# A change to a kernel

A Trainium2 kernel in raw Bass. Each change is traced through the code before it is run; then its result is given, and at the end why.

## The inputs

From the reference program:

~~~python
kernel_name = 'mk_flamingo_gated_d1_seqx_r8_66e871'
~~~

The reference program's inputs, by name, type and shape:

~~~text
x: float32 [8, 256, 128]
ctx_1024: float32 [8, 64, 128]
g_xattn: float32 [1]
g_ffn: float32 [1]
L0_xattn_Wq: float32 [128, 128]
L0_xattn_bq: float32 [128]
L0_xattn_Wk: float32 [128, 128]
L0_xattn_bk: float32 [128]
L0_xattn_Wv: float32 [128, 128]
L0_xattn_bv: float32 [128]
L0_xattn_Wo: float32 [128, 128]
L0_xattn_bo: float32 [128]
L0_ffn_w_router: float32 [128, 8]
L0_ffn_w1: float32 [8, 128, 512]
L0_ffn_b1: float32 [8, 512]
L0_ffn_w2: float32 [8, 512, 128]
L0_ffn_b2: float32 [8, 128]
~~~

## The kernel

This version passes the check below. Parts that the changes do not touch are left out, as marked.

~~~python
import concourse.bass as bass
import numpy as np
from concourse import mybir
from contextlib import ExitStack
F32 = mybir.dt.float32
BF16 = mybir.dt.bfloat16
I32 = mybir.dt.int32
U32 = mybir.dt.uint32
ALU = mybir.AluOpType
ACT = mybir.ActivationFunctionType
AX = mybir.AxisListType
P = 128
B, S, D = 8, 256, 128
N = 64
HEADS = 16
HD = D // HEADS
TOPK = 32
E_N = 8
F = 512
FC = F // P
TILES = B * S // P
PAIRS = HEADS // 2
VW = 2 * HD + 2
SCALE = float(HD) ** -0.5
NEG = -3.0e38
DROP = -float(2 ** 100)
HN = N // 2
HALF = TOPK // 2
# ... lines 29 to 31 left out
CHUNKS = 2
CT = TILES // CHUNKS
UNITS = CT + E_N - 1
RINGS = (4, 6)
PLACES = (range(0, 4), range(4, 10))
TURN_FIRST = 1
WW = 2 * F + FC + D
# ... lines 39 to 46 left out
FIRST_UNITS = 10
TILE_UNITS = 2 * (TILES - FIRST_UNITS)
def build(nc, t):
    ctx = ExitStack()
    with ctx:
        def sb(name, shape, dt=F32):
            return ctx.enter_context(nc.sbuf_tensor(name, shape, dt))
        def ps(name, shape):
            return ctx.enter_context(nc.psum_tensor(name, shape, F32))
# ... lines 56 to 66 left out
        ones_col = sb("ones_col", [P, 1])
        removed_weight = sb("removed_weight", [P, 1])
# ... lines 69 to 78 left out
        bq = sb("bq", [P, 1])
# ... lines 80 to 85 left out
        kb = sb("kb", [P, B, HEADS, N])
        vb = sb("vb", [P, B, PAIRS, VW])
        stats = sb("stats", [P, 2, 6])
        mv = sb("mv", [P, 2, 2])
        rstd = sb("rstd", [P, 2, 3])
        xn = sb("xn", [P, 2, D])
        xn_t = sb("xn_t", [P, 2, P])
        q_t = sb("q_t", [P, 2, P])
        s_sb = sb("s_sb", [P, 2, HEADS, N])
        hi = sb("hi", [P, HEADS, HN])
        pairs = sb("pairs", [P, 2, 2 * HEADS, HN])
        rest = sb("rest", [P, 2 * HEADS, HN])
        ranks = sb("ranks", [P, 2 * HEADS, HALF])
        cross = sb("cross", [P, HEADS, HALF])
        limit = sb("limit", [P, HEADS])
        row_max = sb("row_max", [P, 2, HEADS])
        z_sb = sb("z_sb", [P, 2, PAIRS, P])
        drop = sb("drop", [P, 2, HEADS, N], BF16)
        top_mark = sb("top_mark", [P, 2 * HEADS, HN], BF16)
        count = sb("count", [P, 3])
# ... lines 106 to 110 left out
        p_t = sb("p_t", [P, PAIRS, P])
        rden = sb("rden", [P, HEADS])
        cn = sb("cn", [P, D])
        c_t = sb("c_t", [P, P])
# ... lines 115 to 118 left out
        xn2 = sb("xn2", [P, 2, D])
        xn2_all = sb("xn2_all", [P, TILES, D])
# ... lines 121 to 124 left out
        dl = sb("dl", [P, 8])
        el = sb("el", [P, 8])
        esum = sb("esum", [P, 1])
        share = sb("share", [P, 1])
        share_all = sb("share_all", [P, TILES])
        chosen = sb("chosen", [P, TILES, E_N], BF16)
        before = sb("before", [P, P], BF16)
# ... lines 132 to 140 left out
        slot = sb("slot", [P, CHUNKS, CT], U32)
        past = sb("past", [1, UNITS, E_N])
        expert_f = sb("expert_f", [1, UNITS])
        expert = sb("expert", [1, CHUNKS, UNITS], I32)
        zeros = sb("zeros", [P, D])
        w_ring = sb("w_ring", [P, sum(RINGS), WW])
        xs_ring = sb("xs_ring", [P, sum(RINGS), D])
        xs_t = sb("xs_t", [P, 2, P])
        h_t = sb("h_t", [P, 2, FC, P])
# ... lines 150 to 158 stand in the diff
        ps_total = ps_front[:, 384 + CT * E_N:384 + (CT + 1) * E_N]
        ps_att = ps("ps_att", [P, 512])
        ps_pv = ps_att[:, 0:PAIRS * VW].rearrange("p (j v) -> p j v", v=VW)
        ps_c = ps_x2 = ps_att[:, 144:272]
        ps_o = ps_att[:, 272:400]
        ps_l = ps_att[:, 400:408]
        ps_count = ps_att[0:1, 408:410]
        x_first, x_rest = sem("x_first"), sem("x_rest")
        w_q, w_kv, w_v, w_late, w_moe, consts_in = sem("w_q"), sem("w_kv"), sem("w_v"), sem("w_late"), sem("w_moe"), sem("consts_in")
        consts_set, gate_ready = sem("consts_set"), sem("gate_ready")
        k_mm, k_ready, kb_zero, kb_ready = sem("k_mm"), sem("k_ready"), sem("kb_zero"), sem("kb_ready")
        v_mm, vb_zero, v_ready = sem("v_mm"), sem("vb_zero"), sem("v_ready")
        st1_raw, st1, var1, rsq1, r1 = sem("st1_raw"), sem("st1"), sem("var1"), sem("rsq1"), sem("r1")
        xn_ready, xt_mm, xt_ready, q_mm, q_ready = sem("xn_ready"), sem("xt_mm"), sem("xt_ready"), sem("q_mm"), sem("q_ready")
        s_mm, s_ready = sem("s_mm"), sem("s_ready")
        paired, max_ready, negated = sem("paired"), sem("max_ready"), sem("negated")
        found, marked, penalised, removed = sem("found"), sem("marked"), sem("penalised"), sem("removed")
        crossed, limit_ready, drop_ready, z_ready = sem("crossed"), sem("limit_ready"), sem("drop_ready"), sem("z_ready")
        count_mm, count_read, drop_ok = sem("count_mm"), sem("count_read"), sem("drop_ok")
        drop_id_set, p_mm, pt_ready = sem("drop_id_set"), sem("p_mm"), sem("pt_ready")
        pv_mm, rden_ready, cn_ready, c_mm, ct_ready, o_mm = sem("pv_mm"), sem("rden_ready"), sem("cn_ready"), sem("c_mm"), sem("ct_ready"), sem("o_mm")
        x1_ready = sem("x1_ready")
        st2_raw, st2, var2, rsq2, r2 = sem("st2_raw"), sem("st2"), sem("var2"), sem("rsq2"), sem("r2")
        xn2_kept = sem("xn2_kept")
        xn2_ready, x2_mm, x2_ready, l_mm = sem("xn2_ready"), sem("x2_mm"), sem("x2_ready"), sem("l_mm")
        top_ready, dl_ready, el_ready, idx_ready = sem("top_ready"), sem("dl_ready"), sem("el_ready"), sem("idx_ready")
# ... lines 185 to 190 left out
        xs_mm, xs_ready, h_mm, h_ready, y_mm, y_ready = (sem("xs_mm"), sem("xs_ready"), sem("h_mm"), sem("h_ready"),
                                                        sem("y_mm"), sem("y_ready"))
        out_ready, stored = sem("out_ready"), sem("stored")
        y_out = [sem(f"y_out{ch}") for ch in range(CHUNKS)]
        y_in = [[sem(f"y_in{ch}_{tt}") for tt in range(CT)] for ch in range(CHUNKS)]
        block = ctx.enter_context(nc.Block())
        class Unit:
            def __init__(self, chunk, turn, r, even=0):
                self.chunk, self.slot, self.uses = chunk, PLACES[chunk][r], turn + 1
# ... lines 200 to 205 stand in the diff
            def go(eng):
                def peeled(k):
                    j = 2 * (k - FIRST_UNITS)
                    js = range(j, j + 2) if FIRST_UNITS <= k < TILES else ()
                    step_of(k, k % 2, k, k // 2, [unit(0, j) for j in js])
                k = first
                for a, b in LOOPS:
                    for k in range(k, min(a, last)):
# ... lines 214 to 220 left out
                for k in range(k, last):
                    peeled(k)
            return go
        def units_after(eng, rows, hidden, out):
            first = [unit(0, j) for j in range(TILE_UNITS, UNITS)] + [unit(1, j) for j in range(TURN_FIRST)]
            last = [unit(1, j) for j in range(TURN_FIRST + 2 * RINGS[1], UNITS)]
# ... lines 227 to 244 left out
        def has(k, lag):
            return k is None or 0 <= k - lag < TILES
        def later(k, lag, n):
            return k is None or k - lag >= n
        @block.sync
        def _(sp):
            sp.dma_start(x_all[:, 0:2, :], t["x"][:, 0:2, :]).then_inc(x_first, 16)
            sp.dma_start(const[:], t["const"]).then_inc(consts_in, 16)
            sp.dma_start(wq[:], t["wq"]).then_inc(w_q, 16)
            sp.dma_start(bq[:], t["bq"]).then_inc(w_q, 16)
            sp.wait_ge(k_ready, 1)
            sp.dma_start(x_all[:, 2:TILES, :], t["x"][:, 2:TILES, :]).then_inc(x_rest, 16)
            sp.wait_ge(zeros_set, 1)
            sp.wait_ge(s_ready, 1)
            for ch in range(CHUNKS):
                sp.dma_start(t["xs"][ch].rearrange("(j p) d -> p j d", p=P),
                             zeros[:].unsqueeze(1).to_broadcast([P, UNITS, D])).then_inc(cleared, 16)
# ... lines 262 to 303 left out
            sp.wait_ge(stored, 16 * TILES // 2)
        @block.gpsimd
        def _(pool):
# ... lines 307 to 309 left out
            nc.gpsimd.memset(ones_col[:], 1.0).then_inc(consts_set, 1)
            nc.gpsimd.memset(ones_bf[:], 1.0).then_inc(consts_set, 1)
            nc.gpsimd.memset(lowest[:], NEG).then_inc(consts_set, 1)
            nc.gpsimd.memset(removed_weight[:], DROPPED / REMOVED).then_inc(consts_set, 1)
# ... lines 314 to 321 left out
            def rsqrt(st_sem, var_sem, rsq_sem, r_sem, mv_, r_, n):
                pool.wait_ge(st_sem, n + 1)
                pool.nop(nofuse=True)
                nc.gpsimd.tensor_scalar(r_[:, 2:3], mv_[:, 1:2], EPS, None, ALU.add).then_inc(var_sem, 1)
                pool.wait_ge(var_sem, n + 1)
                nc.gpsimd.tensor_tensor(r_[:, 0:1], r_[:, 2:3], half_neg[:], ALU.pow).then_inc(rsq_sem, 1)
                pool.wait_ge(rsq_sem, n + 1)
                pool.nop(nofuse=True)
                nc.gpsimd.tensor_scalar(r_[:, 1:2], mv_[:, 0:1], r_[:, 0:1], -1.0, ALU.mult, ALU.mult).then_inc(r_sem, 1)
            def spread_keys(b):
                nc.gpsimd.tensor_tensor(kb[:, b, :, :], k_t[:, b, :].unsqueeze(1).to_broadcast([P, HEADS, N]),
                                        head_mask.unsqueeze(2).to_broadcast([P, HEADS, N]),
                                        ALU.mult).then_inc(kb_ready, 1)
            def scatter(ch, tiles):
                pool.wait_ge(cleared, 16 * CHUNKS)
                pool.wait_ge(slot_ready, ch + 1)
                pool.wait_ge(xn2_kept, CT * (ch + 1))
                for tt in tiles:
                    nc.gpsimd.indirect_dma_start(
                        t["xs"][ch], bass.IndirectOffsetOnAxis(slot[:, ch, tt:tt + 1], 0),
                        xn2_all[:, ch * CT + tt, :], None).then_inc(scattered, 16)
            def gather(ch):
                pool.wait_ge(y_out[ch], 16 * UNITS)
                for tt in range(CT):
                    nc.gpsimd.indirect_dma_start(
                        y_back[:, ch, tt, :], None, t["ys"][ch],
                        bass.IndirectOffsetOnAxis(slot[:, ch, tt:tt + 1], 0)).then_inc(y_in[ch][tt], 16)
            def take_out(k, par, side):
                rows = slice(side * HEADS, side * HEADS + HEADS)
                pool.wait_ge(marked, 2 * k + 1 + side)
                pool.nop(nofuse=True)
                nc.gpsimd.tensor_tensor(rest[:, rows, :], top_mark[:, rows, :], lowest[:].unsqueeze(2).to_broadcast([P, HEADS, HN]),
                                        ALU.mult).then_inc(penalised, 1)
                pool.wait_ge(penalised, 2 * k + 1 + side)
                nc.gpsimd.tensor_tensor(rest[:, rows, :], rest[:, rows, :], pairs[:, par, rows, :], ALU.add).then_inc(removed, 1)
            def step(k, par, kk, half, units):
# ... lines 358 to 363 stand in the diff
                        pool.wait_ge(p_mm, k - 1)
                    nc.gpsimd.tensor_tensor(z_sb[:, par].rearrange("p j (h n) -> p (j h) n", h=2), s_sb[:, par],
                                            row_max[:, par].unsqueeze(2).to_broadcast([P, HEADS, N]),
                                            ALU.subtract).then_inc(z_ready, 1)
                if has(kk, 2):
# ... lines 369 to 383 stand in the diff
                    scatter(0, range(CT // 2, CT))
            run(step, -2, TILES + 2)(pool)
            scatter(1, range(CT))
            gather(0)
            gather(1)
        @block.scalar
        def _(act):
# ... lines 391 to 393 left out
            act.dma_start(ctx_twice[:], t["ctx"].unsqueeze(2).to_broadcast([P, B, 2, N])).then_inc(w_v, 16)
# ... lines 395 to 400 left out
            for free_two in (xs_ready, h_ready, y_ready):
                act.sem_inc(free_two, 2)
            def norm(xin, r_, out, r_sem, n, out_sem):
                act.wait_ge(r_sem, n + 1)
                nc.scalar.activation(out, xin, ACT.Identity, scale=r_[:, 0:1], bias=r_[:, 1:2]).then_inc(out_sem, 1)
            def unit_rows(u):
                act.wait_ge(xs_mm, u.n + 1)
                act.wait_ge(h_mm, u.n + 1)
                nc.scalar.activation(xs_t[:, u.par, :], ps_xs, ACT.Copy).then_inc(xs_ready, 1)
            def unit_hidden(u):
# ... lines 411 to 422 stand in the diff
                sel, att, rou = has(kk, 0), has(kk, 1), has(kk, 2)
                u = units or [None, None]
                if u[0]:
                    unit_rows(u[0])
                if rou:
                    if later(kk, 2, 1):
                        act.wait_ge(xn2_kept, k - 2)
                    norm(x1_all[:, bass.ds(k - 2, 1), :], rstd2, xn2[:, par, :], r2, k - 2, xn2_ready)
# ... lines 431 to 441 stand in the diff
                    act.wait_ge(dl_ready, k - 1)
                    nc.scalar.activation(el[:], dl[:], ACT.Exp, accum_out=esum[:]).then_inc(el_ready, 1)
                if u[1]:
                    unit_rows(u[1])
                if att:
                    act.wait_ge(c_mm, k)
                    if later(kk, 1, 1):
                        act.wait_ge(o_mm, k - 1)
# ... lines 450 to 461 stand in the diff
                    norm(x_all[:, bass.ds(k + 2, 1), :], rstd[:, par, :], xn[:, par, :], r1, k + 2, xn_ready)
                if kk == -2:
# ... lines 464 to 490 stand in the diff
                    for hh in range(2):
                        rows = slice(64 * hh, 64 * hh + 64)
                        src = ps_p[rows, :, :].rearrange("p b (j h d) -> p b j h d", h=2, d=HD)[:, :, :, hh, :]
                        nc.scalar.activation(vb[rows, :, :, hh * HD:hh * HD + HD], src, ACT.Copy).then_inc(v_ready, 1)
                    act.wait_ge(w_late, 64)
                    nc.scalar.activation(tg[:], gates[:], ACT.Tanh).then_inc(gate_ready, 1)
            run(step, -2, TILES + 2)(act)
            units_after(act, unit_rows, unit_hidden, unit_out)
        @block.vector
        def _(dve):
            def find(k, par, r, side):
                src = rest[:] if r else pairs[:, par]
                for g in range(side * HEADS, side * HEADS + HEADS):
                    last = nc.vector.max(ranks[:, g, 8 * r:8 * r + 8], src[:, g, :])
                last.then_inc(found, 1)
            def mark(k, par, side):
                rows = slice(side * HEADS, side * HEADS + HEADS)
                dve.wait_ge(found, 4 * k + 1 + side)
                if side == 0 and later(k if type(k) is int else None, 0, 1):
                    dve.wait_ge(count_mm, k)
                nc.vector.scalar_tensor_tensor(top_mark[:, rows, :], pairs[:, par, rows, :], 0.0,
                                               ranks[:, rows, 7:8].to_broadcast([P, HEADS, HN]),
                                               ALU.add, ALU.is_ge, accum_out=count[:, side:side + 1]).then_inc(marked, 1)
# ... lines 514 to 526 left out
            def check_ties(k, par, kk):
                if not has(kk, 1):
                    return
                nxt = (par + 1) % 2
# ... lines 531 to 535 left out
                dve.sem_inc(drop_ok, 1)
            def dispatch(ch):
                p0 = PLANS * ch + 1
                dve.wait_ge(rank_mm, ch + 1)
                nc.vector.tensor_tensor(full[:], ps_total.unsqueeze(2).to_broadcast([P, E_N, CT]),
                                        edges.unsqueeze(1).to_broadcast([P, E_N, CT]), ALU.is_gt).then_inc(plan, 1)
                dve.wait_ge(plan, p0)
                nc.vector.tensor_reduce(n_units[:], full[:], AX.X, ALU.add).then_inc(plan, 1)
                dve.wait_ge(plan, p0 + 1)
                nc.vector.tensor_tensor(upto[:], n_units[:].unsqueeze(1).to_broadcast([P, E_N, E_N]),
                                        upto_mask.rearrange("p (a b) -> p a b", b=E_N), ALU.mult).then_inc(plan, 1)
                dve.wait_ge(plan, p0 + 2)
                nc.vector.tensor_reduce(last_unit[:], upto[:], AX.X, ALU.add).then_inc(plan, 1)
                dve.wait_ge(plan, p0 + 3)
                nc.vector.tensor_tensor(first_unit[:], last_unit[:], n_units[:], ALU.subtract).then_inc(plan, 1)
                dve.wait_ge(plan, p0 + 4)
                nc.vector.scalar_tensor_tensor(place[:], first_unit[:].unsqueeze(1).to_broadcast([P, CT, E_N]), float(P),
                                               ps_rank, ALU.mult, ALU.add).then_inc(plan, 1)
                dve.wait_ge(plan, PLANS * ch + PLACED)
                nc.vector.tensor_tensor(place_own[:], place[:], chosen[:, ch * CT:ch * CT + CT, :], ALU.mult).then_inc(plan, 1)
                dve.wait_ge(plan, p0 + 6)
                nc.vector.tensor_reduce(slot_f[:], place_own[:], AX.X, ALU.add).then_inc(plan, 1)
                nc.vector.tensor_tensor(past[:], last_unit[0:1, :].unsqueeze(1).to_broadcast([1, UNITS, E_N]),
                                        unit_no[0:1, :].unsqueeze(2).to_broadcast([1, UNITS, E_N]), ALU.is_le).then_inc(plan, 1)
                dve.wait_ge(plan, p0 + 7)
                nc.vector.tensor_copy(slot[:, ch, :], slot_f[:]).then_inc(slot_ready, 1)
                dve.wait_ge(plan, p0 + 8)
                nc.vector.tensor_reduce(expert_f[:], past[:], AX.X, ALU.add).then_inc(plan, 1)
                dve.wait_ge(plan, p0 + 9)
                nc.vector.tensor_scalar(expert[:, ch, :], expert_f[:], float(E_N - 1), None, ALU.min).then_inc(expert_ready, 1)
            def combine(ch):
                for tt in range(CT):
                    tile = ch * CT + tt
                    dve.wait_ge(y_in[ch][tt], 16)
                    nc.vector.scalar_tensor_tensor(y_back[:, ch, tt, :], y_back[:, ch, tt, :], share_all[:, tile:tile + 1],
                                                   x1_all[:, tile, :], ALU.mult, ALU.add).then_inc(out_ready, 1)
            def step(k, par, kk, half, units):
                nxt = (par + 1) % 2
                sel, att, rou, fr, nx = has(kk, 0), has(kk, 1), has(kk, 2), has(kk, -2), has(kk, -1)
                if sel:
                    dve.wait_ge(paired, 2 * k + 2)
# ... lines 577 to 579 left out
                if sel:
                    mark(k, par, 0)
                    dve.wait_ge(negated, k + 1)
# ... lines 583 to 590 left out
                if rou:
                    dve.wait_ge(top_ready, k - 1)
                    nc.vector.tensor_scalar(dl[:], top8[:], top8[:, 0:1], None, ALU.subtract).then_inc(dl_ready, 1)
                    nc.vector.max_index(idx8[:], top8[:], ps_l).then_inc(idx_ready, 1)
                if fr:
# ... lines 596 to 599 left out
                    if later(kk, -2, 2):
                        dve.wait_ge(r1, k + 1)
                    nc.vector.bn_stats(stats[:, par, :], x_all[:, bass.ds(k + 2, 1), :].rearrange("p a d -> p (a d)")
                                       ).then_inc(st1_raw, 1)
                if rou:
                    dve.wait_ge(idx_ready, k - 1)
                    nc.vector.tensor_copy(idxf[:], idx8[:, 0:1]).then_inc(idxf_ready, 1)
                if fr:
                    dve.wait_ge(st1_raw, k + 3)
                    dve.nop(nofuse=True)
                    nc.vector.bn_aggr(mv[:, par, :], stats[:, par, :]).then_inc(st1, 1)
                if rou:
                    dve.wait_ge(idxf_ready, k - 1)
                    nc.vector.tensor_scalar(chosen[:, bass.ds(k - 2, 1), :].rearrange("p a e -> p (a e)"), iota8, idxf[:],
                                            None, ALU.is_equal).then_inc(chosen_ready, 1)
                if sel:
                    dve.wait_ge(removed, 2 * k + 1)
                    dve.nop(nofuse=True)
                    find(k, par, 1, 0)
# ... lines 619 to 628 stand in the diff
                                            ).then_inc(share_ready, 1)
                if att:
                    dve.wait_ge(rden_ready, k)
                    nc.vector.tensor_tensor(cn[:].rearrange("p (j h d) -> p j h d", h=2, d=HD),
                                            ps_pv[:, :, 0:2 * HD].rearrange("p j (h d) -> p j h d", h=2),
                                            rden[:].rearrange("p (j h) -> p j h", h=2).unsqueeze(3).to_broadcast([P, PAIRS, 2, HD]),
# ... lines 635 to 651 stand in the diff
                        dve.wait_ge(gate_ready, 1)
                    x1 = x1_all[:, bass.ds(k - 1, 1), :].rearrange("p a d -> p (a d)")
# ... lines 654 to 688 stand in the diff
                    nc.vector.tensor_copy(before[:], const[:, C_BEFORE:C_BEFORE + P]).then_inc(before_set, 1)
            ties = ctx.enter_context(dve.register("ties"))
            run(step, -2, TILES + 2)(dve)
            dve.wait_ge(chosen_ready, TILES)
            dispatch(1)
            dve.wait_ge(share_ready, TILES)
# ... lines 695 to 697 left out
        def _(pe):
            def unit_rows(u, fronts):
                pe.wait_ge(xs_in[u.slot], u.uses * 16)
                pe.wait_ge(xs_ready, u.n + 2)
                pe.wait_ge(q_ready, fronts)
# ... lines 703 to 718 stand in the diff
                nc.tensor.matmul(y, ones_row[:], w_ring[0:1, u.slot, 2 * F + FC:WW], start=False, stop=True).then_inc(y_mm, 1)
            def rank(ch):
                pe.wait_ge(chosen_ready, CT * (ch + 1))
                pe.wait_ge(before_set, 1)
                pe.wait_ge(q_ready, min(CT * (ch + 1) + 3, TILES))
                pe.wait_ge(xs_ready, 2 + ch * TILE_UNITS)
                own = chosen[:, ch * CT:ch * CT + CT, :]
                nc.tensor.matmul(ps_rank, before[:], own, start=True, stop=False)
                for tt in range(CT - 1):
                    left = CT - 1 - tt
                    nc.tensor.matmul(ps_rank[:, tt + 1:CT, :], ones_bf[:],
                                     own[:, tt:tt + 1, :].to_broadcast([P, left, E_N]), start=False, stop=(left == 1))
                for tt in range(CT):
                    last = nc.tensor.matmul(ps_total, ones_bf[:], own[:, tt, :], start=(tt == 0), stop=(tt == CT - 1))
                last.then_inc(rank_mm, 1)
            def step(k, par, kk, half, units):
                nxt = (par + 1) % 2
                att, rou = has(kk, 1), has(kk, 2)
# ... lines 737 to 748 stand in the diff
                    pe.wait_ge(drop_ok, k)
# ... lines 750 to 756 stand in the diff
                                                drop_id[:], start=False, stop=True)
                    last.then_inc(p_mm, 1)
                if u[0]:
                    unit_hidden(u[0])
                if u[1]:
                    unit_rows(u[1], fronts)
                if att:
                    pe.wait_ge(pt_ready, k)
                    if later(kk, 1, 1):
                        pe.wait_ge(idx_ready, k - 1)
                    for j in range(PAIRS):
                        last = nc.tensor.matmul(ps_pv[:, j, :], p_t[:, j, :],
                                                vb[:, bass.ds(att_batch, 1), j, :].rearrange("p a v -> p (a v)"),
                                                start=True, stop=True)
                    last.then_inc(pv_mm, 1)
                if kk == CT + 1:
                    rank(0)
                if u[1]:
                    unit_hidden(u[1])
# ... lines 776 to 793 stand in the diff
                        pe.wait_ge(w_late, 64)
                    nc.tensor.matmul(ps_o, c_t[:], wo[:], start=True, stop=False)
# ... lines 796 to 806 stand in the diff
                        pe.wait_ge(q_ready, k + 2)
                    if units:
                        pe.wait_ge(xs_ready, units[-1].n + 3)
# ... lines 810 to 826 stand in the diff
                    last.then_inc(v_mm, 1)
            pe.sem_inc(h_mm, 2)
            pe.sem_inc(y_mm, 2)
            pe.wait_ge(w_kv, 48)
            nc.tensor.matmul(ps_s[:, 0:8, :], wk[:], ctx_t[:], start=True, stop=True).then_inc(k_mm, 1)
            pe.wait_ge(consts_in, 16)
            run(step, -2, TILES + 2)(pe)
            rank(1)
            pe.wait_ge(plan, PLANS + PLACED)
            units_after(pe, lambda u: unit_rows(u, TILES), unit_hidden, unit_out)
# ... lines 837 to 880 left out
~~~

## The check

Each version is built for the chip and then run in the instruction-level simulator with its race detector on. The run must end, and the outputs must be finite and agree with the reference within bounds. A version can fail by a data race, a semaphore race, a deadlock, NaN or inf, wrong values, a read of memory that it has not written, or a refusal by the build. The simulator fills memory that was never written with NaN and refuses most reads of bytes that still belong to an earlier tile.

## Change 1, to the kernel above

~~~diff
--- before.py
+++ after.py
@@ -150,9 +150,9 @@
         y_all = sb("y_all", [P, 2 * UNITS, D])
         y_back = x_all[:].rearrange("p (c t) d -> p c t d", c=CHUNKS)
         ps_s = ps("ps_s", [P, HEADS, N])
-        ps_p = ps_s[:].rearrange("p (j h) n -> p j (h n)", h=2)
-        ps_h = [ps(f"ps_h{i}", [P, FC, P]) for i in range(2)]
-        ps_y = [ps(f"ps_y{i}", [P, 512])[:, 0:D] for i in range(2)]
+        ps_p = ps("ps_p", [P, PAIRS, P])
+        ps_h = [ps("ps_h", [P, FC, P]), ps_s[:, 0:HEADS // 2, :].rearrange("p (c q) n -> p c (q n)", c=FC)]
+        ps_y = [ps("ps_y", [P, 512])[:, 0:D], ps_p[:, 0, :]]
         ps_front = ps("ps_front", [P, 512])
         ps_xt, ps_q, ps_xs = ps_front[:, 0:128], ps_front[:, 128:256], ps_front[:, 256:384]
         ps_rank = ps_front[:, 384:384 + CT * E_N].rearrange("p (t e) -> p t e", e=E_N)
@@ -200,6 +200,8 @@
                 self.j = turn * RINGS[chunk] + r
                 self.n = self.j + chunk * UNITS
                 self.par = even if type(turn) is not int else self.n % 2
+                beside_tiles = chunk == 0 and (type(turn) is not int or self.n < TILE_UNITS)
+                self.bank, self.back = (0, 1) if beside_tiles else (self.par, 2)
         def unit(chunk, j):
             return Unit(chunk, j // RINGS[chunk], j % RINGS[chunk])
         def run(step_of, first, last):
@@ -358,6 +360,15 @@
                 if has(kk, 0):
                     take_out(k, par, 0)
                     take_out(k, par, 1)
+                if kk == CT + 1:
+                    scatter(0, range(CT // 2))
+                if has(kk, -2):
+                    rsqrt(st1, var1, rsq1, r1, mv[:, par, :], rstd[:, par, :], k + 2)
+                if kk is not None:
+                    if kk == -2:
+                        pool.wait_ge(k_ready, 1)
+                    for b in range(2 * kk + 3, min(2 * kk + 5, B)) if kk > -2 else (0,):
+                        spread_keys(b)
                 if has(kk, 0):
                     pool.wait_ge(max_ready, k + 1)
                     if later(kk, 0, 2):
@@ -369,15 +380,6 @@
                     pool.wait_ge(xn2_ready, k - 1)
                     nc.gpsimd.tensor_copy(xn2_all[:, bass.ds(k - 2, 1), :].rearrange("p a d -> p (a d)"), xn2[:, par, :]
                                           ).then_inc(xn2_kept, 1)
-                if kk == CT + 1:
-                    scatter(0, range(CT // 2))
-                if has(kk, -2):
-                    rsqrt(st1, var1, rsq1, r1, mv[:, par, :], rstd[:, par, :], k + 2)
-                if kk is not None:
-                    if kk == -2:
-                        pool.wait_ge(k_ready, 1)
-                    for b in range(2 * kk + 3, min(2 * kk + 5, B)) if kk > -2 else (0,):
-                        spread_keys(b)
                 if has(kk, 1):
                     rsqrt(st2, var2, rsq2, r2, mv2[:], rstd2[:], k - 1)
                 if kk == CT + 1:
@@ -411,12 +413,12 @@
                 act.wait_ge(h_mm, u.n + 3)
                 act.wait_ge(y_mm, u.n + 1)
                 for c in range(FC):
-                    last = nc.scalar.activation(h_t[:, u.par, c, :], ps_h[u.par][:, c, :], ACT.Relu,
+                    last = nc.scalar.activation(h_t[:, u.par, c, :], ps_h[u.bank][:, c, :], ACT.Relu,
                                                 bias=w_ring[:, u.slot, 2 * F + c:2 * F + c + 1])
                 last.then_inc(h_ready, 1)
             def unit_out(u):
                 act.wait_ge(y_mm, u.n + 3)
-                nc.scalar.activation(y_all[:, bass.ds(u.n, 1), :].rearrange("p a d -> p (a d)"), ps_y[u.par], ACT.Copy
+                nc.scalar.activation(y_all[:, bass.ds(u.n, 1), :].rearrange("p a d -> p (a d)"), ps_y[u.bank], ACT.Copy
                                      ).then_inc(y_ready, 1)
             def step(k, par, kk, half, units):
                 nxt = (par + 1) % 2
@@ -431,11 +433,17 @@
                 if rou:
                     act.wait_ge(x2_mm, k - 1)
                     nc.scalar.activation(xn2_t[:], ps_x2, ACT.Copy).then_inc(x2_ready, 1)
+                if has(kk, -1):
+                    act.wait_ge(s_mm, k + 2)
+                    if later(kk, -1, 2):
+                        act.wait_ge(z_ready, k)
+                        act.wait_ge(drop_ok, k)
+                    nc.scalar.activation(s_sb[:, nxt], ps_s[:], ACT.Copy).then_inc(s_ready, 1)
                 if att:
                     act.wait_ge(p_mm, k)
                     if later(kk, 1, 1):
                         act.wait_ge(pv_mm, k - 1)
-                    nc.scalar.activation(p_t[:], ps_p, ACT.Exp, scale=SCALE).then_inc(pt_ready, 1)
+                    nc.scalar.activation(p_t[:], ps_p[:], ACT.Exp, scale=SCALE).then_inc(pt_ready, 1)
                 if u[0]:
                     unit_hidden(u[0])
                 if rou:
@@ -450,12 +458,6 @@
                     nc.scalar.activation(c_t[:], ps_c, ACT.Copy).then_inc(ct_ready, 1)
                 if u[1]:
                     unit_hidden(u[1])
-                if has(kk, -1):
-                    act.wait_ge(s_mm, k + 2)
-                    if later(kk, -1, 2):
-                        act.wait_ge(z_ready, k)
-                        act.wait_ge(drop_ok, k)
-                    nc.scalar.activation(s_sb[:, nxt], ps_s[:], ACT.Copy).then_inc(s_ready, 1)
                 if u[0]:
                     unit_out(u[0])
                 if has(kk, -2):
@@ -464,27 +466,27 @@
                     act.wait_ge(w_kv, 48)
                     act.wait_ge(k_mm, 1)
                     nc.scalar.activation(k_t[:], ps_s[:, 0:8, :], ACT.Identity, bias=bk[:]).then_inc(k_ready, 1)
+                if has(kk, -2):
+                    act.wait_ge(xt_mm, k + 3)
+                    nc.scalar.activation(xn_t[:, par, :], ps_xt, ACT.Copy).then_inc(xt_ready, 1)
+                if has(kk, -2):
+                    if kk == -2:
+                        act.wait_ge(w_q, 32)
+                    act.wait_ge(q_mm, k + 3)
+                    nc.scalar.activation(q_t[:, par, :], ps_q, ACT.Identity, bias=bq[:]).then_inc(q_ready, 1)
+                if has(kk, -1):
+                    act.wait_ge(paired, 2 * k + 3)
+                    if later(kk, -1, 2):
+                        act.wait_ge(removed, 2 * k)
+                    nc.scalar.activation(pairs[:, nxt, HEADS:2 * HEADS, :], hi[:], ACT.Copy, scale=-1.0).then_inc(negated, 1)
                 if sel:
                     act.wait_ge(count_mm, k + 1)
                     if later(kk, 0, 1):
                         act.wait_ge(drop_ok, k)
                     nc.scalar.activation(count_sq[:], ps_count, ACT.Square, bias=less_dropped[:], accum_out=count_off[:]
                                          ).then_inc(count_read, 1)
-                if has(kk, -2):
-                    act.wait_ge(xt_mm, k + 3)
-                    nc.scalar.activation(xn_t[:, par, :], ps_xt, ACT.Copy).then_inc(xt_ready, 1)
-                if has(kk, -1):
-                    act.wait_ge(paired, 2 * k + 3)
-                    if later(kk, -1, 2):
-                        act.wait_ge(removed, 2 * k)
-                    nc.scalar.activation(pairs[:, nxt, HEADS:2 * HEADS, :], hi[:], ACT.Copy, scale=-1.0).then_inc(negated, 1)
                 if u[1]:
                     unit_out(u[1])
-                if has(kk, -2):
-                    if kk == -2:
-                        act.wait_ge(w_q, 32)
-                    act.wait_ge(q_mm, k + 3)
-                    nc.scalar.activation(q_t[:, par, :], ps_q, ACT.Identity, bias=bq[:]).then_inc(q_ready, 1)
                 if kk == -1:
                     act.wait_ge(v_mm, 1)
                     act.wait_ge(vb_zero, 3)
@@ -619,10 +621,29 @@
                 if rou:
                     dve.wait_ge(el_ready, k - 1)
                     nc.vector.reciprocal(share[:], esum[:]).then_inc(share_a, 1)
+                if sel:
+                    dve.wait_ge(removed, 2 * k + 2)
+                    dve.nop(nofuse=True)
+                    find(k, par, 1, 1)
+                if nx:
+                    low, high = s_sb[:, nxt, :, 0:HN], s_sb[:, nxt, :, HN:N]
+                    dve.wait_ge(s_ready, k + 2)
+                    if later(kk, -1, 1):
+                        dve.wait_ge(negated, k + 1)
+                    nc.vector.tensor_tensor(hi[:], low, high, ALU.max).then_inc(paired, 1)
+                if sel:
+                    dve.wait_ge(found, 4 * k + 4)
+                    nc.vector.scalar_tensor_tensor(cross[:], ranks[:, HEADS:2 * HEADS, :], -1.0, ranks[:, 0:HEADS, :],
+                                                   ALU.mult, ALU.min).then_inc(crossed, 1)
+                if nx:
+                    nc.vector.tensor_tensor(pairs[:, nxt, 0:HEADS, :], low, high, ALU.min).then_inc(paired, 1)
                 if att:
                     dve.wait_ge(pv_mm, k)
                     den = ps_pv[:, :, 2 * HD:VW]
                     nc.vector.reciprocal(rden[:].rearrange("p (j h) -> p j h", h=2), den).then_inc(rden_ready, 1)
+                if sel:
+                    dve.wait_ge(crossed, k + 1)
+                    nc.vector.tensor_reduce(limit[:], cross[:], AX.X, ALU.max).then_inc(limit_ready, 1)
                 if rou:
                     dve.wait_ge(share_a, k - 1)
                     nc.vector.tensor_scalar(share_all[:, bass.ds(k - 2, 1)], share[:], tg[:, 1:2], None, ALU.mult
@@ -635,17 +656,18 @@
                                             ALU.mult).then_inc(cn_ready, 1)
                 if kk == CT + 1:
                     dispatch(0)
+                if nx:
+                    dve.wait_ge(paired, 2 * k + 3)
+                    if later(kk, -1, 2):
+                        dve.wait_ge(z_ready, k)
+                    nc.vector.tensor_reduce(row_max[:, nxt], hi[:], AX.X, ALU.max).then_inc(max_ready, 1)
                 if sel:
-                    dve.wait_ge(removed, 2 * k + 2)
-                    dve.nop(nofuse=True)
-                    find(k, par, 1, 1)
-                if sel:
-                    dve.wait_ge(found, 4 * k + 4)
-                    nc.vector.scalar_tensor_tensor(cross[:], ranks[:, HEADS:2 * HEADS, :], -1.0, ranks[:, 0:HEADS, :],
-                                                   ALU.mult, ALU.min).then_inc(crossed, 1)
-                if sel:
-                    dve.wait_ge(crossed, k + 1)
-                    nc.vector.tensor_reduce(limit[:], cross[:], AX.X, ALU.max).then_inc(limit_ready, 1)
+                    dve.wait_ge(limit_ready, k + 1)
+                    if later(kk, 0, 2):
+                        dve.wait_ge(p_mm, k - 1)
+                    nc.vector.scalar_tensor_tensor(drop[:, par], s_sb[:, par], 0.0,
+                                                   limit[:].unsqueeze(2).to_broadcast([P, HEADS, N]),
+                                                   ALU.add, ALU.is_le, accum_out=count[:, 2:3]).then_inc(drop_ready, 1)
                 if att:
                     dve.wait_ge(o_mm, k)
                     if kk == 1:
@@ -654,35 +676,16 @@
                     nc.vector.scalar_tensor_tensor(x1, ps_o, tg[:, 0:1],
                                                    x_all[:, bass.ds(k - 1, 1), :].rearrange("p a d -> p (a d)"),
                                                    ALU.mult, ALU.add).then_inc(x1_ready, 1)
-                if sel:
-                    dve.wait_ge(limit_ready, k + 1)
-                    if later(kk, 0, 2):
-                        dve.wait_ge(p_mm, k - 1)
-                    nc.vector.scalar_tensor_tensor(drop[:, par], s_sb[:, par], 0.0,
-                                                   limit[:].unsqueeze(2).to_broadcast([P, HEADS, N]),
-                                                   ALU.add, ALU.is_le, accum_out=count[:, 2:3]).then_inc(drop_ready, 1)
                 if att:
                     dve.wait_ge(x1_ready, k)
                     dve.nop(nofuse=True)
                     nc.vector.bn_stats(stats2[:], x1).then_inc(st2_raw, 1)
-                if nx:
-                    low, high = s_sb[:, nxt, :, 0:HN], s_sb[:, nxt, :, HN:N]
-                    dve.wait_ge(s_ready, k + 2)
-                    if later(kk, -1, 1):
-                        dve.wait_ge(negated, k + 1)
-                    nc.vector.tensor_tensor(hi[:], low, high, ALU.max).then_inc(paired, 1)
                 if att:
                     dve.wait_ge(st2_raw, k)
                     if later(kk, 1, 1):
                         dve.wait_ge(r2, k - 1)
                     dve.nop(nofuse=True)
                     nc.vector.bn_aggr(mv2[:], stats2[:]).then_inc(st2, 1)
-                if nx:
-                    nc.vector.tensor_tensor(pairs[:, nxt, 0:HEADS, :], low, high, ALU.min).then_inc(paired, 1)
-                    dve.wait_ge(paired, 2 * k + 3)
-                    if later(kk, -1, 2):
-                        dve.wait_ge(z_ready, k)
-                    nc.vector.tensor_reduce(row_max[:, nxt], hi[:], AX.X, ALU.max).then_inc(max_ready, 1)
                 if kk == -1:
                     dve.wait_ge(consts_in, 16)
                     nc.vector.tensor_scalar(drop_id[:], ident, DROP, None, ALU.mult).then_inc(drop_id_set, 1)
@@ -703,16 +706,16 @@
                 nc.tensor.transpose(ps_xs, xs_ring[:, u.slot, :], ident).then_inc(xs_mm, 1)
             def unit_hidden(u):
                 pe.wait_ge(w_in[u.slot], u.uses * 16)
-                pe.wait_ge(h_ready, u.n + 1)
+                pe.wait_ge(h_ready, u.n + 3 - u.back)
                 pe.wait_ge(xs_ready, u.n + 3)
                 for c in range(FC):
-                    last = nc.tensor.matmul(ps_h[u.par][:, c, :], w_ring[:, u.slot, c * P:c * P + P],
+                    last = nc.tensor.matmul(ps_h[u.bank][:, c, :], w_ring[:, u.slot, c * P:c * P + P],
                                             xs_t[:, u.par, :], start=True, stop=True)
                 last.then_inc(h_mm, 1)
             def unit_out(u):
-                pe.wait_ge(y_ready, u.n + 1)
+                pe.wait_ge(y_ready, u.n + 3 - u.back)
                 pe.wait_ge(h_ready, u.n + 3)
-                y = ps_y[u.par]
+                y = ps_y[u.bank]
                 for c in range(FC):
                     nc.tensor.matmul(y, h_t[:, u.par, c, :], w_ring[:, u.slot, F + c * D:F + c * D + D],
                                      start=(c == 0), stop=False)
@@ -737,12 +740,28 @@
                 att_batch, next_batch = (half - 1 + par, half + par) if kk is None else ((kk - 1) // 2, (kk + 1) // 2)
                 fronts = k + 2 if kk is None else min(kk + 2, TILES)
                 u = units or [None, None]
+                def scores(hh):
+                    heads = slice(8 * hh, 8 * hh + 8)
+                    mm = nc.tensor.matmul(ps_s[:, heads, :], q_t[:, nxt, :],
+                                          kb[:, bass.ds(next_batch, 1), heads, :].rearrange("p a h n -> p (a h n)"),
+                                          start=True, stop=True)
+                    if hh == 1:
+                        mm.then_inc(s_mm, 1)
                 if u[0]:
                     unit_rows(u[0], fronts)
+                if has(kk, -1):
+                    pe.wait_ge(q_ready, k + 2)
+                    pe.wait_ge(kb_ready, B if kk is None else next_batch + 1)
+                    if later(kk, -1, 1):
+                        pe.wait_ge(s_ready, k + 1)
+                    scores(0)
                 if rou:
                     pe.wait_ge(xn2_ready, k - 1)
                     pe.wait_ge(count_read, k if kk is None or kk <= TILES else TILES)
                     nc.tensor.transpose(ps_x2, xn2[:, par, :], ident).then_inc(x2_mm, 1)
+                if has(kk, -1):
+                    scores(1)
+                if rou:
                     pe.wait_ge(x2_ready, k - 1)
                     nc.tensor.matmul(ps_l, xn2_t[:], wr[:], start=True, stop=True).then_inc(l_mm, 1)
                 if att:
@@ -750,7 +769,10 @@
                     pe.wait_ge(z_ready, k)
                     if kk == 1:
                         pe.wait_ge(drop_id_set, 1)
-                    pe.wait_ge(s_ready, (k + 1) if kk is None or kk < TILES else TILES)
+                    if kk == 1:
+                        pe.wait_ge(v_ready, 2)
+                    if later(kk, 1, 1):
+                        pe.wait_ge(pt_ready, k - 1)
                     for j in range(PAIRS):
                         nc.tensor.matmul(ps_p[:, j, :], z_sb[:, nxt, j, :], ident, start=True, stop=False, is_transpose=True)
                         last = nc.tensor.matmul(ps_p[:, j, :], drop[:, nxt, 2 * j:2 * j + 2, :].rearrange("p h n -> p (h n)"),
@@ -776,18 +798,6 @@
                 if att:
                     pe.wait_ge(cn_ready, k)
                     nc.tensor.transpose(ps_c, cn[:], ident).then_inc(c_mm, 1)
-                if has(kk, -1):
-                    pe.wait_ge(q_ready, k + 2)
-                    pe.wait_ge(kb_ready, B if kk is None else next_batch + 1)
-                    if kk == 0:
-                        pe.wait_ge(v_ready, 2)
-                    if not att and later(kk, -1, 1):
-                        pe.wait_ge(s_ready, k + 1)
-                    for hh in range(2):
-                        last = nc.tensor.matmul(ps_s[:, 8 * hh:8 * hh + 8, :], q_t[:, nxt, :],
-                                                kb[:, bass.ds(next_batch, 1), 8 * hh:8 * hh + 8, :].rearrange("p a h n -> p (a h n)"),
-                                                start=True, stop=True)
-                    last.then_inc(s_mm, 1)
                 if att:
                     pe.wait_ge(ct_ready, k)
                     if kk == 1:
@@ -796,11 +806,6 @@
                     nc.tensor.matmul(ps_o, ones_row[:], bo_row[:], start=False, stop=True).then_inc(o_mm, 1)
                 if u[0]:
                     unit_out(u[0])
-                if has(kk, 0):
-                    pe.wait_ge(drop_ready, k + 1)
-                    nc.tensor.matmul(ps_count[:, 0:1], count[:, 2:3], ones_col[:], start=True, stop=True)
-                    nc.tensor.matmul(ps_count[:, 1:2], count[:, 0:1], removed_weight[:], start=True, stop=False)
-                    nc.tensor.matmul(ps_count[:, 1:2], count[:, 1:2], removed_weight[:], start=False, stop=True).then_inc(count_mm, 1)
                 if has(kk, -2):
                     pe.wait_ge(xn_ready, k + 3)
                     if later(kk, -2, 1):
@@ -810,17 +815,21 @@
                     if kk == CT + 1:
                         pe.wait_ge(plan, PLACED)
                     nc.tensor.transpose(ps_xt, xn[:, par, :], ident).then_inc(xt_mm, 1)
-                if u[1]:
-                    unit_out(u[1])
                 if has(kk, -2):
                     pe.wait_ge(xt_ready, k + 3)
                     if kk == -2:
                         pe.wait_ge(w_q, 32)
                     nc.tensor.matmul(ps_q, wq[:], xn_t[:, par, :], start=True, stop=True).then_inc(q_mm, 1)
+                if has(kk, 0):
+                    pe.wait_ge(drop_ready, k + 1)
+                    nc.tensor.matmul(ps_count[:, 0:1], count[:, 2:3], ones_col[:], start=True, stop=True)
+                    nc.tensor.matmul(ps_count[:, 1:2], count[:, 0:1], removed_weight[:], start=True, stop=False)
+                    nc.tensor.matmul(ps_count[:, 1:2], count[:, 1:2], removed_weight[:], start=False, stop=True).then_inc(count_mm, 1)
+                if u[1]:
+                    unit_out(u[1])
                 if kk == -1:
                     pe.wait_ge(w_v, 48)
                     pe.wait_ge(consts_set, 7)
-                    pe.wait_ge(s_ready, 1)
                     for b in range(B):
                         nc.tensor.matmul(ps_p[:, b, :], ctx_twice[:, b].rearrange("p a n -> p (a n)"), wv[:], start=True, stop=False)
                         last = nc.tensor.matmul(ps_p[:, b, :], ones_row[:], bv_row[:], start=False, stop=True)
~~~

### Trace

1. The hunks, in order.
   - PSUM: `ps_p` becomes its own [P, 8, 128] tensor. `ps_h[1]` becomes a view of `ps_s[:, 0:8]`, and `ps_y[1]` becomes `ps_p[:, 0, :]`.
   - `Unit`: adds `bank` and `back`.
   - Pool: `scatter(0, range(CT // 2))`, `rsqrt(st1...)` and `spread_keys` move above the `z_sb` subtract and above the `xn2_all` copy.
   - ACT `unit_hidden`/`unit_out`: index by `u.bank`.
   - ACT step: the `s_sb` copy moves before Exp. The `q_t`, `pairs` negate and `count_sq` operations are reordered.
   - DVE: `find(k, par, 1, 1)`, `hi`, `cross`, `pairs`, `limit` and `row_max` are interleaved earlier. `drop` moves before `x1`.
   - PE units: waits become `u.n + 3 - u.back`, with bank indices.
   - PE step: scores are split into `scores(0)` and `scores(1)` and moved early. The P matmuls lose the `s_ready` wait and gain `v_ready` and `pt_ready` waits. The count matmuls move after `ps_q`. The `kk == -1` block loses `s_ready`.

2. PSUM space. `ps_s` is 16*64*4 = 4096 B, 2 banks. `ps_p` is 8*128*4 = 4096 B, 2 banks. `ps_h` takes 2048 B, 1 bank, and `ps_y` 1, `ps_front` 1, `ps_att` 1. The sum is 8 banks, 16 KiB, exactly the limit. The view of `ps_s[:, 0:8, :]` with c=4 gives q=2 and rows of 128 contiguous values, so it stays within one bank. This closes.

3. Unit bank turnover. TILES = 8*256/128 = 16, CT = 8, UNITS = 15 and TILE_UNITS = 12. `h_ready` starts at 2, so unit m's hidden leaves it at m+3. Beside tiles, unit 1 waits for 1+3-1 = 3, which is unit 0's read of bank 0. Unit 12 has par 0 and back 2 and waits for 13, which covers only unit 10, while unit 11 also used bank 0. Is unit 11 uncovered? PE `unit_out(11)` already did `pe.wait_ge(h_ready, u.n + 3)`, that is 14, so `ps_h[0]` is free. For `ps_y[0]`, unit 12 waits for `h_ready` 15. That increment comes from an ACT instruction behind `unit_out(11)`, and ACT's queue is strict FIFO by the PSUM page of the Trainium skill. For completion there is a further line: unit 11's `y_ready` brings 14 and is issued before unit 12's chain of rows and hidden. The overlap of neighbouring ACTIVATEs is short against that chain, so no fault is established.

4. Scores. At kk=-1, `scores(0)` needs `q_ready` 1 and `kb_ready` 1; `spread_keys(0)` ran at kk=-2. At kk=0 it needs `s_ready` 1, ACT's copy of tile 0. At kk=1 it needs `kb_ready` 2, and Pool at kk=-1 spread batches 1 and 2. The two halves write separate banks, and `s_mm` rides on the second. These close.

5. V projection. It writes `ps_p`, now separate from `ps_s`, so the dropped `s_ready` wait loses nothing. The first P matmul at kk=1 waits for `v_ready` 2, and later ones wait for `pt_ready` k-1. These close too.

6. DVE order and the `ps_att` bank. The order is now `drop` (drop_ready k+1), then `dve.wait_ge(o_mm, k)` and the `x1` read of `ps_o`. PE after `o_mm` waits for `xn_ready`, `q_ready`, `xt_ready` and `drop_ready` k+1, then writes `ps_count`, columns 408:410 of the same bank. Does any of these imply `x1_ready`? `xn_ready` comes from `r1`, which comes from `st1`, earlier on DVE. Neither `xt_ready` nor `drop_ready` follows `x1`. Before the change `x1` stood ahead of `drop`, so `drop_ready` followed it. From k=1 a TensorE write and a VectorE read of one bank are unordered, in different bytes. The PSUM page of the Trainium skill calls simultaneous access of this kind a collision whichever bytes are touched. This stays open as a possible bank conflict; whether the accesses meet depends on timing.

7. Pool order at kk = CT+1 = 9. The printed order is `take_out` twice, then `if kk == CT + 1: scatter(0, range(CT // 2))`, then `rsqrt`, spreads and `z`, and only then, under `has(kk, 2)`, the copy `...then_inc(xn2_kept, 1)`. Inside `scatter` stands `pool.wait_ge(xn2_kept, CT * (ch + 1))`, which is 8 for ch=0.

8. Count of `xn2_kept`. The first copy is at k=2 for tile 0, giving 1. At k=3 it is 2, a middle trip k=5 gives 4, and k=8 copies tile 6, giving 7. The eighth increment is tile 7's, at k=9, since k-2 = 7. It now stands behind the scatter on the same Pool stream. The only printed increment of `xn2_kept` is that Pool copy; ACT merely waits on it. Before the change the copy preceded the scatter, so 8 was reachable.

9. Can the other waits of `scatter` still be met? `cleared` comes from SP. `slot_ready` 1 needs DVE `dispatch(0)`, which needs PE `rank(0)`, which needs `chosen_ready` 8, produced in step 9 from earlier tiles. Those can arrive. The `xn2_kept` wait cannot, as Pool waits at 7 for its own later instruction. Without Pool, `z_ready` 10 never comes, so PE's P matmuls of step 10 stop, and then ACT and DVE.

10. Remaining places. ACT's `q_t` before `count_sq` matches PE's `ps_q` before the count matmuls. `negated` waits for `paired` 2k+3, now issued earlier by DVE. `hi` waits for `negated` k+1 from the previous step. `row_max` waits for `z_ready` k, from the previous Pool step. No second cycle appears.

11. Weighing. The `xn2_kept` self-wait at step 9 is certain on every schedule. The unordered `ps_att` accesses of step 6 come earlier in the run, but need a bank-level clash in disjoint bytes to be seen. The forecast is a hang of Pool at `scatter(0, range(CT // 2))`, with the bank conflict as the main alternative.

Verdict before the run: it deadlocks (chance of passing: 2 in 100).

### Result

The version failed with a data race.

~~~text
PsumBankConflict: PSUM bank conflict (core 0): PE WRITE(ps_att) and the earlier DVE READ(ps_att) both use PSUM bank 7, partitions 0-31, and nothing orders them: the earlier instruction is DVE instruction #160 and engine PE is only synchronized with DVE instructions through #159.
Prior Instruction I-2308 : DVE TensorScalarPtr wait:S[gate_ready]>=1 out=[dt.float32@x1_all_set:[[2048, 128], [1, 128]]] in=[dt.float32@ps_att_set+272:[[512, 128], [1, 128]], dt.float32@tg_set:[[2, 128], [1, 1]], dt.float32@x_all_set:[[2048, 128], [1, 128]]] op0=AluOpType.mult reverse0=False op1=AluOpType.add reverse1=False apply_transpose=False is_tensor_scalar_addr=False is_scalar_tensor_tensor=True is_tensor_tensor_scan=False negate_second_output=False  update:S[x1_ready]++1
Current Instruction I-4544 :  PE Matmult wait:S[drop_ready]>=2 out=[dt.float32@ps_att_set+408:[[512, 1], [1, 1]]] in=[dt.float32@ones_col_set:[[1, 128], [1, 1]], dt.float32@count_set+2:[[3, 128], [1, 1]]] start_tensor_calc=True stop_tensor_calc=True tile_size=(128, 32) tile_position=(0, 0) 
~~~

## Trying a fix

Step 6 found this: PE I-4544 writes `ps_att` column 408 after `drop_ready` 2, unordered with DVE I-2308, instruction #160, reading bank 7. Waiting on PE for `x1_ready` keeps `drop` early. The `scatter` self-wait of steps 7 to 9 needs moving behind the `xn2_kept` copy.

~~~diff
--- before.py
+++ after.py
@@ -361,6 +361,4 @@
                     take_out(k, par, 0)
                     take_out(k, par, 1)
-                if kk == CT + 1:
-                    scatter(0, range(CT // 2))
                 if has(kk, -2):
                     rsqrt(st1, var1, rsq1, r1, mv[:, par, :], rstd[:, par, :], k + 2)
@@ -380,5 +378,7 @@
                     pool.wait_ge(xn2_ready, k - 1)
                     nc.gpsimd.tensor_copy(xn2_all[:, bass.ds(k - 2, 1), :].rearrange("p a d -> p (a d)"), xn2[:, par, :]
-                                          ).then_inc(xn2_kept, 1)
+                                           ).then_inc(xn2_kept, 1)
+                if kk == CT + 1:
+                    scatter(0, range(CT // 2))
                 if has(kk, 1):
                     rsqrt(st2, var2, rsq2, r2, mv2[:], rstd2[:], k - 1)
@@ -822,4 +822,6 @@
                     nc.tensor.matmul(ps_q, wq[:], xn_t[:, par, :], start=True, stop=True).then_inc(q_mm, 1)
                 if has(kk, 0):
+                    if att:
+                        pe.wait_ge(x1_ready, k)
                     pe.wait_ge(drop_ready, k + 1)
                     nc.tensor.matmul(ps_count[:, 0:1], count[:, 2:3], ones_col[:], start=True, stop=True)
~~~

`x1` of step k brings `x1_ready` to k and waits only for `o_mm` k, which PE issues before the count matmuls, so no cycle arises. At step 9 the eighth `xn2_kept` increment now precedes the scatter, while `rsqrt` and `spread_keys` stay early. No PSUM is added. The remaining risk is a later fault in the unit banks or in left-out lines; the printed orders close. Chance of passing: 85 in 100.

The patched version passed the check.

The pass confirms both changes together, not on a chip. The `x1_ready` wait cures the race, giving up the overlap of the count matmuls with `x1`; the later `scatter(0, range(CT // 2))` gives up that part of the change. No run tested the scatter change alone. The forecast's "waits only for `o_mm` k" is false at kk=1: `dve.wait_ge(gate_ready, 1)` stands there too, met by ACT's step -1.

## Why change 1 failed

The message gives the rule: accesses of two engines to one PSUM bank in the same 32 partitions must be ordered. Before the change `x1` stood ahead of `drop`, so `pe.wait_ge(drop_ready, k + 1)` covered the read. The PSUM page of the Trainium skill says such a collision raises an error even at disjoint columns and mostly gives wrong reads. A chip would be harmed whenever the two overlap in time (not run).

The trace in hindsight. Step 6 found the exact pair. Step 11 then ranked it second, saying that the accesses "need a bank-level clash in disjoint bytes to be seen". That is false of this checker. The message says "nothing orders them" and names no overlap, so a missing order suffices. It is already missing at kk=1, eight steps before the hang.

The self-wait that steps 7 to 9 find holds by the printed lines. Step 9 places the first stop of the other engines too late. The `rsqrt(st1, ...)` also stands behind the scatter, so ACT's `norm(..., r1, k + 2, xn_ready)` would wait in vain for `r1` 12, and PE's `pe.wait_ge(xn_ready, k + 3)` would stop in step 9, before the P matmuls of step 10. This second fault was never seen in a run: the race stopped the first run, and the patched version lacks it, since the `xn2_all` copy there stands ahead of `scatter(0, range(CT // 2))`.

Step 3 closed the reuse of `ps_y[0]` by unit 12 partly on a short overlap of ACTIVATEs, which orders nothing. The point rests instead on PE's wait for `h_ready` 15: `run(step, -2, TILES + 2)(act)` puts `unit_out(11)` on ACT ahead of the instruction of `units_after` that brings that count.

To carry over. When a change reorders two instructions on one engine, list every wait on the semaphore of the one moved earlier and ask which accesses it used to cover, counting neighbours in the same PSUM bank and 32-partition quadrant, and whether another wait still covers them. A missing order at an early step outranks a certain hang at a later one, since this checker reports unordered bank accesses without needing them to overlap.
